# A change to a kernel

A Trainium2 kernel in raw Bass. Each change is traced through the code before it is run; then its result is given, and at the end why.

## The inputs

From the reference program:

~~~python
kernel_name = 'mk_seq_preln_d1_jaxref_r8_e315f4'
~~~

The reference program's inputs, by name, type and shape:

~~~text
L0_attn_x: float32 [1, 2048, 128]
L0_attn_W_in: float32 [576, 128]
L0_attn_dw_weight: float32 [256, 4]
L0_attn_dw_bias: float32 [256]
L0_attn_W_bc: float32 [4096, 256]
L0_attn_W_out: float32 [128, 256]
L0_attn_skip: float32 [256]
L0_attn_A_log: float32 [32, 32]
L0_attn_dt_bias: float32 [32]
L0_ffn_W1: float32 [512, 128]
L0_ffn_b1: float32 [512]
L0_ffn_W2: float32 [128, 512]
L0_ffn_b2: float32 [128]
L0_ffn_scale: float32 []
~~~

## The kernel

This version passes the check below. Parts that the changes do not touch are left out, as marked.

~~~python
from contextlib import ExitStack
import numpy as np
# ... lines 3 to 8 stand in the diff
T = 2048
DM = 128
DI = 256
NH = 32
NS = 32
DH = DI // NH
KC = 4
FF = 512
L = 32
TB = 256
NB = T // TB
CH = TB // L
G = NH // 4
GC = G * CH
HG = GC // 2
TT = T // P
NQ = 4
# ... lines 26 to 28 left out
DT_MIN, DT_MAX, K_MAX = 1e-4, 0.1, 0.5
FG = 4
# ... lines 31 to 38 stand in the diff
        w_bc = sb("w_bc", [P, 2, NQ * NH * NS])
        w_out = sb("w_out", [P, 2, DM])
        conv_w = sb("conv_w", [P, 2, KC])
# ... lines 42 to 49 stand in the diff
        one = sb("one", [P, 1])
        a_exp = sb("a_exp", [P, NS])
        ln_stats = sb("ln_stats", [P, TT, 6])
        ln_mv = sb("ln_mv", [P, TT, 2])
        ln_rstd = sb("ln_rstd", [P, TT])
        xnT = sb("xnT", [P, T])
        x1 = xnT[:, :].rearrange("p (i d) -> p i d", d=DM)
# ... lines 57 to 63 stand in the diff
        alpha = sb("alpha", [P, GC, L])
        rec_t = sb("rec_t", [P, 2, 2, HG])
        Z = sb("Z", [P, 2, GC, L + 1])
        S = sb("S", [P, 2, GC, L + 1])
        E = sb("E", [P, 2, GC, L])
        C = sb("C", [P, 2, GC, L])
        psi_end = sb("psi_end", [P, 2, 2, G, CH])
# ... lines 71 to 89 stand in the diff
        wv = w_bc[:, :, :].rearrange("p a b -> p (a b)")
        w1 = wv[:, 0:FF]
# ... lines 92 to 100 left out
        ps = ctx.enter_context(nc.psum_tensor("ps", [P, 8, 512], F32))
        psf = ps[:, :, :].rearrange("p b c -> p (b c)")
        def slot(gh):
            return psf[:, 1024 * gh:1024 * gh + 1024]
        def slot3(gh):
            return slot(gh).rearrange("p (a l) -> p a l", l=L)
# ... lines 107 to 110 left out
        pro = sem("pro")
        pro_act = sem("pro_act")
        pro_pe = sem("pro_pe")
        x4_stored = sem("x4_stored")
        x4_ready = sem("x4_ready")
        coef_mm = sem("coef_mm")
        d_out = sem("d_out")
# ... lines 118 to 121 left out
        coef_used = sem("coef_used")
        rec_m = sem("rec_m")
        rec_a = sem("rec_a")
        val_mm = sem("val_mm")
        vr_ready = sem("vr_ready")
        gate_ready = sem("gate_ready")
# ... lines 128 to 132 left out
        sq_ready = sem("sq_ready")
        raw_ready = sem("raw_ready")
# ... lines 135 to 143 stand in the diff
        ub_ready = sem("ub_ready")
        begun = sem("begun")
        clearing = sem("clearing")
# ... lines 147 to 152 stand in the diff
        vb_ready = sem("vb_ready")
        y_mm = sem("y_mm")
        yg_step = sem("yg_step")
        out_mm = sem("out_mm")
        x1_ready = sem("x1_ready")
# ... lines 158 to 163 left out
        h_ready = sem("h_ready")
        o_mm = sem("o_mm")
# ... lines 166 to 179 stand in the diff
        @block.sync
        def _(sp):
            sp.dma_start(xin, a["x"].rearrange("(i p) d -> p i d", p=P)).then_inc(x_loaded, 16)
            for dst, src in loads:
# ... lines 184 to 188 left out
            for half in range(2):
                sp.dma_start(w_bc[:, half, :], a["w_bc"][half]).then_inc(w_loaded, 16)
            xtiles = a["x"].rearrange("(b i p) d -> b p i d", i=2, p=P)
            x4_dram = a["x4"]
            sp.wait_ge(pro_act, PRO_ACT)
# ... lines 194 to 209 stand in the diff
            sp.dma_start(b2b, a["b2"].partition_broadcast(P)).then_inc(ffn_w, 16)
            sp.dma_start(b1, a["b1"]).then_inc(ffn_w, 16)
            sp.dma_start(scale, a["scale"].partition_broadcast(P)).then_inc(ffn_w, 16)
            sp.wait_ge(fv, FV_XN)
            sp.dma_start(lt[0:1, :].rearrange("o (t d) -> o t d", d=DM), xn2[1:17, 0, :]).then_inc(lt_moved, 16)
            yd = a["y"].rearrange("(i p) d -> p i d", p=P)
            for f in range(FG):
                sp.wait_ge(o_step, 2 * (f + 1))
                sp.dma_start(yd[:, 4 * f:4 * f + 4, :], yout[:, 4 * f:4 * f + 4, :]).then_inc(stored, 16)
# ... lines 219 to 241 stand in the diff
                        mm = pe.matmul(ps[:, 6 + k, TB * half:TB * half + TB], w_in[:, col:col + P],
                                       xnT[:, bass.ts(b, TB)], start=True, stop=True)
                    mm.then_inc(val_mm, 1)
            def bc_products(b):
                def sums(k):
                    q, gh = k // 2, k % 2
                    pe.wait_ge(sq_ready, 8 * b + k + 1)
                    for g4 in range(4):
                        g = 4 * gh + g4
                        mm = pe.matmul(ps[32 * q:32 * q + 32, 4, 0:TB], band[:, 28 - 4 * g:60 - 4 * g],
# ... lines 252 to 259 stand in the diff
                    if k >= 2:
                        pe.wait_ge(raw_ready, 8 * b + k - 1)
                    for g4 in range(4):
                        col = (q * G + 4 * gh + g4) * P
                        for half in range(2):
                            mm = pe.matmul(slot(gh)[:, TB * g4:TB * g4 + TB], w_bc[:, half, col:col + P],
                                           V[:, half, :], start=(half == 0), stop=(half == 1))
                    mm.then_inc(w_mm, 1)
                    if k >= 1:
# ... lines 269 to 323 stand in the diff
                        gc = g * CH + c
                        out = ps[32 * (g % 4):32 * (g % 4) + 32, 4, (g // 4) * TB + c * L:(g // 4) * TB + c * L + L]
                        pe.matmul(out, ub[:, gc, :], GM[:, gc, :], start=True, stop=False)
                        pe.matmul(out, vb[:, c % 2, 0, g, :], C[:, 0, gc, :], start=False, stop=False)
                        mm = pe.matmul(out, vb[:, c % 2, 1, g, :], C[:, 1, gc, :], start=False, stop=True)
                    mm.then_inc(y_mm, 1)
                pe.wait_ge(yg_step, 3 * b + 3)
                for i in range(2):
                    for half in range(2):
                        mm = pe.matmul(ps[:, 5, DM * i:DM * i + DM], YG[:, half, P * i:P * i + P], w_out[:, half, :],
# ... lines 334 to 339 left out
            for i in range(TT):
                pe.wait_ge(pro_act, 1 + i // 4 + 1)
                mm = pe.matmul(psf[:, 2048 + 64 * i:2048 + 64 * i + 64], xnT[:, P * i:P * i + P],
                               w_in[:, 2 * DI:], start=True, stop=True)
            mm.then_inc(pro_pe, 1)
            pe.wait_ge(pro, PRO_PAR)
            for i in range(TT):
# ... lines 347 to 366 stand in the diff
                pe.transpose(psf[:, DM * i:DM * i + DM], xn2[:, i, :], ident[:, :]).then_inc(fp, 1)
            pe.wait_ge(lt_moved, 16)
            pe.wait_ge(x1_ready, NB + 1)
# ... lines 370 to 373 left out
            for q in range(4):
                for r in range(4):
                    mm = pe.matmul(ps[:, 5, DM * q + 32 * r:DM * q + 32 * r + 32], token(10 + 2 * r),
# ... lines 377 to 387 left out
            def back(f):
                pe.wait_ge(h_ready, 4 * f + 4)
                if f >= 2:
                    pe.wait_ge(o_step, 2 * f - 3)
                for i in range(4):
                    for hb in range(4):
                        mm = pe.matmul(ps[:, 4 + f % 2, DM * i:DM * i + DM], hT[:, f % 2, hb, P * i:P * i + P],
                                       w2[:, hb, :], start=(hb == 0), stop=(hb == 3))
                mm.then_inc(o_mm, 1)
            hidden(0)
            for f in range(FG):
                if f + 1 < FG:
                    hidden(f + 1)
# ... lines 401 to 412 stand in the diff
                act.activation(pi[:, :, 1:], bt[:, :, 1:], ACT.Exp, scale=-1.0).then_inc(pi_ready, 1)
            def front(b):
# ... lines 415 to 423 left out
                for half in range(2):
                    act.activation(V[:, half, :], YG[:, half, :], ACT.Silu,
                                   bias=conv_b[:, half:half + 1]).then_inc(v_ready, 1)
                for k in range(8):
                    q, gh = k // 2, k % 2
                    act.wait_ge(w_mm, 8 * b + k + 1)
                    if k >= 2:
                        act.wait_ge(nrm_mm, 8 * b + k - 1)
                    act.activation(sq[:, k % 2, :], slot(gh), ACT.Square).then_inc(sq_ready, 1)
# ... lines 433 to 459 stand in the diff
            for k in range(4):
                act.wait_ge(pro_pe, 4 * k + 4)
                act.activation(xnT[:, 512 * k:512 * k + 512], ps[:, k, :], ACT.Copy).then_inc(pro_act, 1)
            act.wait_ge(w_loaded, 16 * NLOAD)
# ... lines 464 to 481 stand in the diff
                act.wait_ge(fp, 4 * k + 4)
                act.activation(xn2T[:, 512 * k:512 * k + 512], ps[:, k, :], ACT.Copy).then_inc(fa, 1)
            for k in range(4 * FG):
# ... lines 485 to 488 left out
                act.activation(hT[:, f % 2, hb, :], ps[:, 6 + k % 2, :], ACT.Gelu,
# ... lines 490 to 517 stand in the diff
            pool.memset(S[:, 0, :, 0:1], 0.0).then_inc(zeroed, 1)
            pool.memset(S[:, 1, :, 0:1], 1.0).then_inc(zeroed, 1)
# ... lines 520 to 555 stand in the diff
                        for gh in range(2):
                            r = slice(HG * gh, HG * gh + HG)
                            if n:
                                dve.wait_ge(rec_a, REC * b + n - 2 + gh + 1)
                            m = coefs[:, r].unsqueeze(1).broadcast_to([P, 2, HG])
                            dve.tensor_tensor(rec_t[:, gh], m, src[:, :, r], ALU.mult).then_inc(rec_m, 1)
                        for gh in range(2):
                            r = slice(HG * gh, HG * gh + HG)
                            dve.wait_ge(rec_m, REC * b + n + gh + 1)
                            dve.tensor_tensor(dst[:, :, r, k + 1], dst[:, :, r, k], rec_t[:, gh],
                                              ALU.add if i else ALU.subtract).then_inc(rec_a, 1)
            def convolution(b):
# ... lines 568 to 571 left out
                for k in range(1, KC):
                    for half in range(2):
                        dve.wait_ge(conv_step, 8 * b + 2 * (k - 1) + half + 1)
                        dve.scalar_tensor_tensor(out=YG[:, half, :], in0=VR[:, half, k:k + TB],
                                                 scalar=conv_w[:, half, k:k + 1], in1=YG[:, half, :],
                                                 op0=ALU.mult, op1=ALU.add).then_inc(conv_step, 1)
                dve.wait_ge(conv_step, 8 * b + 8)
                dve.tensor_copy(VR[:, :, 0:KC - 1], VR[:, :, TB:]).then_inc(tail_ready, 1)
                dve.wait_ge(v_ready, 2 * b + 2)
                dve.transpose(VT[:, :].rearrange("p a b c -> p (a b c)"),
# ... lines 582 to 633 stand in the diff
                    dve.scalar_tensor_tensor(out=YG[:, half, :], in0=V[:, half, :], scalar=skip[:, half:half + 1],
                                             in1=ps[:, 4, TB * half:TB * half + TB], op0=ALU.mult,
                                             op1=ALU.add).then_inc(yg_step, 1)
                dve.wait_ge(yg_step, 3 * b + 2)
                dve.tensor_tensor(YG[:, :, :], YG[:, :, :], GS[:, :, :], ALU.mult).then_inc(yg_step, 1)
# ... lines 639 to 643 left out
            def link(ins):
                count[0] += 1
                ins.then_inc(pro, 1)
                dve.wait_ge(pro, count[0])
# ... lines 648 to 686 left out
            link(dve.tensor_copy(dt_again, dt))
            link(dve.tensor_tensor(dt2, dt, dt, ALU.mult))
            link(dve.tensor_scalar(w, w, 1.0, None, ALU.add))
# ... lines 690 to 730 stand in the diff
            dve.wait_ge(fv, 4)
            for i in range(TT):
                dve.tensor_scalar(xn2[:, i, :], x1[:, i, :], ln_mv[:, i, 0:1], ln_rstd[:, i:i + 1],
                                  ALU.subtract, ALU.mult).then_inc(fv, 1)
# ... lines 735 to 740 left out
            dve.tensor_tensor(x1, x1, b2b.unsqueeze(1).broadcast_to([P, TT, DM]), ALU.add).then_inc(fv, 1)
            dve.wait_ge(fv, FV_XN + 3)
            for f in range(FG):
                dve.wait_ge(o_mm, f + 1)
# ... lines 745 to 751 stand in the diff
    import numpy as _np
# ... lines 753 to 760 left out
    rows = _np.arange(P)
    cols = _np.arange(NH * NS)
    arrays = {
        "x": f["L0_attn_x"].reshape(T, DM), "w_in": win, "w_bc": wbc,
# ... lines 765 to 770 stand in the diff
        "band": (_np.arange(60)[None, :] == 28 + rows[:, None] // NS).astype(_np.float32),
        "ident": _np.eye(P, dtype=_np.float32),
        "causal": (rows[:, None] % L <= _np.arange(L)[None, :]).astype(_np.float32),
    }
    nc = _bacc.Bacc("TRN2", target_bir_lowering=False, num_devices=1)
    args, feed = {}, {}
    for name, shape in _SHAPES.items():
        arr = _np.ascontiguousarray(arrays[name])
        assert arr.shape == shape, (name, arr.shape, shape)
# ... lines 780 to 785 stand in the diff
    return r.results[0]["out_y"].reshape(1, T, DM)
~~~

## The check

Each version is built for the chip and then run in the instruction-level simulator with its race detector on. The run must end, and the outputs must be finite and agree with the reference within bounds. A version can fail by a data race, a semaphore race, a deadlock, NaN or inf, wrong values, a read of memory that it has not written, or a refusal by the build. The simulator fills memory that was never written with NaN and refuses most reads of bytes that still belong to an earlier tile.

## Change 1, to the kernel above

~~~diff
--- before.py
+++ after.py
@@ -3,6 +3,7 @@
 import concourse.bass as bass
 from concourse import mybir
 F32 = mybir.dt.float32
+BF16 = mybir.dt.bfloat16
 ALU = mybir.AluOpType
 ACT = mybir.ActivationFunctionType
 P = 128
@@ -31,8 +32,8 @@
 FT = T // FG
 def mixer_kernel(nc, a):
     with ExitStack() as ctx:
-        def sb(name, shape):
-            return ctx.enter_context(nc.sbuf_tensor(name, shape, F32))
+        def sb(name, shape, dt=F32):
+            return ctx.enter_context(nc.sbuf_tensor(name, shape, dt))
         def sem(name):
             return ctx.enter_context(nc.semaphore(name))
         w_in = sb("w_in", [P, 2 * DI + 2 * NH])
@@ -42,8 +43,9 @@
         conv_b = sb("conv_b", [P, 2])
         skip = sb("skip", [P, 2])
         dt_bias = sb("dt_bias", [P, NH])
-        sel = sb("sel", [P, NH * NS])
+        sel3 = sb("sel3", [3 * NH, NH * NS], BF16)
         coef = sb("coef", [P, NH * NS])
+        a_ch = sb("a_ch", [P, G])
         band = sb("band", [P, 60])
         ident = sb("ident", [P, P])
         causal = sb("causal", [P, L])
@@ -57,7 +59,12 @@
         x4 = sb("x4", [P, TB])
         xt = sb("xt", [P, 2, DM])
         raw = sb("raw", [P, NQ, GC, L])
+        x4b = sb("x4b", [3 * NH, TB], BF16)
         rt = sb("rt", [P, TB])
+        rt_hi = sb("rt_hi", [P, TB], BF16)
+        rt_mid = sb("rt_mid", [P, TB], BF16)
+        rt_lo = sb("rt_lo", [P, TB], BF16)
+        rt3 = sb("rt3", [3 * NH, NQ, TB], BF16)
         pd = sb("pd", [P, GC, L + 1])
         pi = sb("pi", [P, GC, L + 1])
         bt = sb("bt", [P, GC, L + 1])
@@ -71,19 +78,26 @@
         VR = sb("VR", [P, 2, TB + KC - 1])
         V = sb("V", [P, 2, TB])
         GS = sb("GS", [P, 2, TB])
-        VT = sb("VT", [P, 2, CH, L])
         YG = sb("YG", [P, 2, TB])
-        kin = sb("kin", [P, GC, 2, DH])
-        st = sb("st", [P, 2, 2, G, DH])
+        carry = sb("carry", [P, 2, G, DH])
         st_t = sb("st_t", [P, 2, G, DH])
         st_z = sb("st_z", [P, 2, G, DH])
         st_s = sb("st_s", [P, 2, G, DH])
         vb = sb("vb", [P, 2, 2, G, 4 * DH])
+        VT = YG[:, :, :].rearrange("p a (c l) -> p a c l", l=L)
+        raw_flat = raw[:, :].rearrange("p q a l -> p q (a l)")
+        kraw = [raw_flat[:, 0, 1024 * gh:1024 * gh + 512].rearrange("p (a m) -> p a m", m=4 * DH) for gh in range(2)]
+        kin = raw_flat[:, 2, 0:1024].rearrange("p (c k g d) -> p c k g d", c=CH, k=2, g=G)
+        hist = raw_flat[:, 3, 0:1024].rearrange("p (c k g d) -> p c k g d", c=CH, k=2, g=G)
+        st = [carry] + [hist[:, c] for c in range(1, CH)] + [carry]
         GM = raw[:, 0]
         ub = raw[:, 1]
         ET = raw[:, 2:4]
         sq = C[:, 0].rearrange("p a b -> p (a b)").rearrange("p (k c) -> p k c", k=2)
         xT4 = raw[:, 0].rearrange("p a b -> p (a b)")
+        xres = raw[:, 2].rearrange("p a b -> p (a b)")
+        xsplit = [raw[:, 1].rearrange("p a b -> p (a b)").bitcast(BF16)[:, T * k:T * k + T] for k in range(2)]
+        xsplit.append(raw[:, 3].rearrange("p a b -> p (a b)").bitcast(BF16)[:, 0:T])
         xin = E[:, 0].rearrange("p a b -> p (a b)").rearrange("p (i d) -> p i d", d=DM)
         par = C[:, :].rearrange("p a b c -> p (a b c)")[:, 0:TT * 4 * NH].rearrange("p (i k h) -> p i k h", k=4, h=NH)
         tmpf = C[:, :].rearrange("p a b c -> p (a b c)")[:, 2048:4096].rearrange("p (k i h) -> p k i h", k=4, h=NH)
@@ -135,9 +149,11 @@
         nrm_mm = sem("nrm_mm")
         root = sem("root")
         rt_step = sem("rt_step")
+        rt3_ready = sem("rt3_ready")
         r_mm = sem("r_mm")
         normed = sem("normed")
         ec = sem("ec")
+        ec_pool = sem("ec_pool")
         et_ready = sem("et_ready")
         psi_ready = sem("psi_ready")
         ub_zero = sem("ub_zero")
@@ -147,6 +163,7 @@
         g_mm = sem("g_mm")
         gm_ready = sem("gm_ready")
         k_mm = sem("k_mm")
+        kraw_ready = sem("kraw_ready")
         kin_ready = sem("kin_ready")
         st_step = sem("st_step")
         st_ready = sem("st_ready")
@@ -166,14 +183,16 @@
         o_step = sem("o_step")
         stored = sem("stored")
         REC = 2 * 2 * L
-        EC = 13
+        EC = 22
+        RT = 7
         PRO_XN = 2 * TT + 2 + 1
         PRO_EXP = 2 * TT + 2 + TT + 3
-        PRO_PAR = PRO_EXP + 22
-        PRO_ACT = 1 + 4 + 2 + 4
+        PRO_PAR = PRO_EXP + 21
+        PRO_SPLIT = PRO_PAR + 4
+        PRO_ACT = 1 + 4 + 3 + 4
         FV_XN = 4 + TT
         block = ctx.enter_context(nc.Block())
-        loads = [(w_in, a["w_in"]), (sel, a["sel"]), (band, a["band"]), (ident, a["ident"]),
+        loads = [(w_in, a["w_in"]), (coef, a["sel"]), (a_ch, a["A_ch"]), (band, a["band"]), (ident, a["ident"]),
                  (causal, a["causal"]), (conv_w, a["conv_w"]), (conv_b, a["conv_b"]), (skip, a["skip"]),
                  (w_out, a["w_out"])]
         NLOAD = len(loads) + 7
@@ -194,16 +213,31 @@
             sp.dma_start(x4_dram, xT4).then_inc(x4_stored, 16)
             sp.wait_ge(x4_stored, 16)
             x4_blocks = x4_dram.rearrange("p (b t) -> b p t", t=TB)
+            for k in range(3):
+                if k == 0:
+                    sp.wait_ge(pro, PRO_SPLIT)
+                sp.dma_start(a["x4b"][NH * k:NH * k + NH, :], xsplit[k][0:NH, :]).then_inc(x4_stored, 16)
+            sp.wait_ge(x4_stored, 64)
+            x4b_blocks = a["x4b"].rearrange("p (b t) -> b p t", t=TB)
             def block_rows(b):
                 sp.dma_start(x4[:, :], x4_blocks[b]).then_inc(x4_ready, 16)
+                sp.dma_start(x4b[:, :], x4b_blocks[b]).then_inc(x4_ready, 16)
                 sp.wait_ge(x_loaded, 16)
                 sp.wait_ge(x1_ready, b + 1)
                 sp.dma_start(xt[:, :, :], xtiles[b]).then_inc(xt_loaded, 16)
+            def scale_rows(b):
+                for k, part in enumerate((rt_hi, rt_mid, rt_lo)):
+                    sp.wait_ge(rt_step, RT * b + (4, 6, 7)[k])
+                    for q in range(NQ):
+                        sp.dma_start(rt3[NH * k:NH * k + NH, q, :],
+                                     part[NH * q:NH * q + NH, :]).then_inc(rt3_ready, 16)
             block_rows(0)
+            scale_rows(0)
             with sp.Fori(1, NB) as b:
-                sp.wait_ge(x4_stored, 16)
-                sp.wait_ge(rt_step, 3 * b)
+                sp.wait_ge(x4_stored, 64)
+                sp.wait_ge(coef_used, 10 * b)
                 block_rows(b)
+                scale_rows(b)
             sp.wait_ge(w_mm, 8 * NB)
             sp.dma_start(w1, a["w1"]).then_inc(ffn_w, 16)
             sp.dma_start(w2, a["w2"]).then_inc(ffn_w, 16)
@@ -219,23 +253,25 @@
             sp.wait_ge(stored, 16 * FG)
         @block.tensor
         def _(pe):
-            def coefficients(b):
-                pe.wait_ge(x4_ready, 16 * b + 16)
-                for kind, rows in enumerate((slice(64, 128), slice(32, 64), slice(0, 32))):
-                    for gh in range(2):
-                        if kind == 0:
-                            pe.wait_ge(normed, 8 * b)
-                        elif kind == 1:
-                            pe.wait_ge(d_out, 2 * b + gh + 1)
-                        else:
-                            pe.wait_ge(coef_used, 4 * b + gh + 1)
-                        for g4 in range(4):
-                            g = 4 * gh + g4
-                            mm = pe.matmul(slot(gh)[:, TB * g4:TB * g4 + TB], coef[rows, P * g:P * g + P],
-                                           x4[rows, :], start=True, stop=True)
-                        mm.then_inc(coef_mm, 1)
+            def d_rows(b):
+                pe.wait_ge(x4_ready, 32 * b + 32)
+                pe.wait_ge(normed, 8 * b)
+                for gh in range(2):
+                    for g4 in range(4):
+                        g = 4 * gh + g4
+                        mm = pe.matmul(slot(gh)[:, TB * g4:TB * g4 + TB], coef[:, P * g:P * g + P], x4[:, :],
+                                       start=True, stop=True)
+                    mm.then_inc(coef_mm, 1)
+            def dt_rows(b):
+                for gh in range(2):
+                    pe.wait_ge(d_out, 2 * b + gh + 1)
+                    for g4 in range(4):
+                        g = 4 * gh + g4
+                        mm = pe.matmul(slot(gh)[:, TB * g4:TB * g4 + TB], sel3[:, P * g:P * g + P], x4b[:, :],
+                                       start=True, stop=True)
+                    mm.then_inc(coef_mm, 1)
             def value_gate(b):
-                pe.wait_ge(gm_ready, 4 * b)
+                pe.wait_ge(gm_ready, 8 * b)
                 for k in range(2):
                     for half in range(2):
                         col = DI * k + P * half
@@ -252,8 +288,7 @@
                                        sq[:, k % 2, TB * g4:TB * g4 + TB], start=(g == 0), stop=(g == G - 1))
                     mm.then_inc(nrm_mm, 1)
                 pe.wait_ge(v_ready, 2 * b + 2)
-                pe.wait_ge(kin_ready, 4 * b)
-                pe.wait_ge(coef_used, 4 * b + 4)
+                pe.wait_ge(coef_used, 10 * b + 10)
                 pe.wait_ge(yg_step, 3 * b)
                 for k in range(8):
                     q, gh = k // 2, k % 2
@@ -269,55 +304,56 @@
                         sums(k - 1)
                 sums(7)
             def scales(b):
-                pe.wait_ge(rt_step, 3 * b + 3)
                 pe.wait_ge(raw_ready, 8 * b + 8)
+                pe.wait_ge(rt3_ready, 192 * (b + 1))
                 for k in range(8):
-                    q, gh = k // 2, k % 2
+                    gh, q = k // 4, k % 4
                     if k >= 2:
                         pe.wait_ge(normed, 8 * b + k - 1)
                     for g4 in range(4):
                         g = 4 * gh + g4
-                        mm = pe.matmul(slot(gh)[:, TB * g4:TB * g4 + TB], sel[32 * q:32 * q + 32, P * g:P * g + P],
-                                       rt[32 * q:32 * q + 32, :], start=True, stop=True)
+                        mm = pe.matmul(slot(k % 2)[:, TB * g4:TB * g4 + TB], sel3[:, P * g:P * g + P], rt3[:, q, :],
+                                       start=True, stop=True)
                     mm.then_inc(r_mm, 1)
-            def scores(b):
-                pe.wait_ge(ec, EC * b + EC)
-                pe.wait_ge(root, b + 1)
-                pe.wait_ge(x1_ready, b + 1)
-                pe.wait_ge(vr_ready, b + 1)
-                pe.wait_ge(gate_ready, b + 1)
+            def scores(b, gh):
+                pe.wait_ge(ec, EC * b + 11 * gh + 11)
+                pe.wait_ge(ec_pool, 6 * b + 3 * gh + 3)
+                pe.wait_ge(kraw_ready, 2 * b + gh + 1)
+                if gh == 0:
+                    pe.wait_ge(x1_ready, b + 1)
+                    pe.wait_ge(vr_ready, b + 1)
+                    pe.wait_ge(gate_ready, b + 1)
+                else:
+                    pe.wait_ge(gm_ready, 8 * b + 4)
                 pe.sem_inc(begun, 1)
-                for m in range(GC // 4):
+                for m in range(HG // 4):
                     for r in range(4):
                         for comp in range(2):
                             for j in range(4):
                                 bank = (j + r) % 4
-                                gc = (GC // 4) * bank + m
+                                gc = HG * gh + (HG // 4) * bank + m
                                 rows = slice(32 * j, 32 * j + 32)
                                 mm = pe.matmul(ps[rows, 4 + bank, L * m:L * m + L], E[rows, comp, gc, :],
                                                C[rows, comp, gc, :], start=(comp == 0), stop=(comp == 1))
                 mm.then_inc(g_mm, 1)
-            def chunk_inputs(b, last):
-                if last:
-                    pe.wait_ge(normed, 8 * b + 8)
+            def chunk_inputs(b, gh):
+                pe.wait_ge(et_ready, 4 * b + 2 * gh + 2)
+                pe.wait_ge(ub_ready, 32 * b + 16 * gh + 16)
+                if gh == 0:
+                    pe.wait_ge(root, b + 1)
                 else:
-                    pe.wait_ge(coef_used, 4 * b + 8)
-                pe.wait_ge(et_ready, 2 * b + 2)
-                pe.wait_ge(ub_ready, 16 * b + 16)
+                    pe.wait_ge(gm_ready, 8 * b + 4)
                 pe.sem_inc(begun, 1)
-                for m in range(GC // 4):
-                    for r in range(4):
-                        for comp in range(2):
-                            for j in range(4):
-                                bank = (j + r) % 4
-                                gc = (GC // 4) * bank + m
-                                rows = slice(32 * j, 32 * j + 32)
-                                col = 2 * DH * m + DH * comp
-                                mm = pe.matmul(ps[rows, bank, col:col + DH], ET[rows, comp, gc, :],
-                                               ub[rows, gc, DH * j:DH * j + DH], start=True, stop=True)
+                for c in range(CH):
+                    for comp in range(2):
+                        for g4 in range(4):
+                            gc = (4 * gh + g4) * CH + c
+                            col = 4 * DH * (2 * c + comp)
+                            mm = pe.matmul(ps[32 * g4:32 * g4 + 32, 4, col:col + 4 * DH], ET[:, comp, gc, :],
+                                           ub[:, gc, :], start=True, stop=True)
                 mm.then_inc(k_mm, 1)
             def outputs(b):
-                pe.wait_ge(gm_ready, 4 * b + 4)
+                pe.wait_ge(gm_ready, 8 * b + 8)
                 for c in range(CH):
                     pe.wait_ge(vb_ready, 32 * b + 4 * c + 5)
                     for g in range(G):
@@ -347,20 +383,25 @@
                 mm = pe.transpose(psf[:, P * i:P * i + P], par[:, i].rearrange("p k h -> p (k h)"), ident[:, :])
             mm.then_inc(pro_pe, 1)
             pe.wait_ge(pro_act, PRO_ACT)
-            coefficients(0)
+            d_rows(0)
+            dt_rows(0)
             value_gate(0)
             bc_products(0)
             scales(0)
             with pe.Fori(1, NB) as b:
-                coefficients(b)
-                scores(b - 1)
-                chunk_inputs(b - 1, False)
+                d_rows(b)
+                chunk_inputs(b - 1, 0)
+                scores(b - 1, 0)
+                dt_rows(b)
+                chunk_inputs(b - 1, 1)
+                scores(b - 1, 1)
                 outputs(b - 1)
                 value_gate(b)
                 bc_products(b)
                 scales(b)
-            scores(NB - 1)
-            chunk_inputs(NB - 1, True)
+            for gh in range(2):
+                chunk_inputs(NB - 1, gh)
+                scores(NB - 1, gh)
             outputs(NB - 1)
             for i in range(TT):
                 pe.wait_ge(fv, 4 + i + 1)
@@ -401,12 +442,13 @@
                 back(f)
         @block.scalar
         def _(act):
-            def coefficients(b):
+            def d_copies(b):
                 for gh in range(2):
-                    act.wait_ge(coef_mm, 6 * b + gh + 1)
+                    act.wait_ge(coef_mm, 4 * b + gh + 1)
                     if gh == 0:
                         act.wait_ge(rec_a, REC * b)
                     act.activation(bt[:, HG * gh:HG * gh + HG, 1:], slot3(gh), ACT.Copy).then_inc(d_out, 1)
+            def inverse_products(b):
                 act.wait_ge(pd_ready, b + 1)
                 act.activation(bt[:, :, 1:], pd[:, :, 1:], ACT.Ln).then_inc(ln_ready, 1)
                 act.wait_ge(ln_ready, b + 1)
@@ -433,27 +475,34 @@
                     act.activation(raw[:, q, HG * gh:HG * gh + HG, :], slot3(gh), ACT.Copy).then_inc(raw_ready, 1)
                 act.wait_ge(nrm_mm, 8 * b + 8)
                 act.activation(rt[:, :], ps[:, 4, 0:TB], ACT.Sqrt).then_inc(root, 1)
-            def values(b):
-                act.wait_ge(ub_zero, b + 1)
+            def values(b, gh):
+                act.wait_ge(ub_zero, 2 * b + gh + 1)
                 act.wait_ge(vt_ready, b + 1)
-                ubv = ub.rearrange("p (e f c) m -> p e f c m", e=2, f=4)
                 for j in range(4):
                     for g4 in range(4):
-                        act.activation(ubv[32 * j:32 * j + 32, :, g4, :, DH * j:DH * j + DH],
-                                       VT[32 * g4:32 * g4 + 32, :, :, DH * j:DH * j + DH],
+                        gc = (4 * gh + g4) * CH
+                        act.activation(ub[32 * j:32 * j + 32, gc:gc + CH, DH * j:DH * j + DH],
+                                       VT[32 * g4:32 * g4 + 32, gh, :, DH * j:DH * j + DH],
                                        ACT.Copy).then_inc(ub_ready, 1)
-            def back(b):
-                act.wait_ge(k_mm, b + 1)
-                for i in range(4):
-                    act.activation(kin[:, 16 * i:16 * i + 16].rearrange("p a c d -> p (a c d)"), ps[:, i, 0:256],
-                                   ACT.Copy).then_inc(kin_ready, 1)
+            def input_copy(b, gh):
+                act.wait_ge(k_mm, 2 * b + gh + 1)
+                act.activation(kraw[gh], ps[:, 4, :].rearrange("p (a m) -> p a m", m=4 * DH),
+                               ACT.Copy).then_inc(kraw_ready, 1)
+            def input_moves(b, gh):
+                act.wait_ge(kraw_ready, 2 * b + gh + 1)
+                for j in range(4):
+                    for g4 in range(4):
+                        act.activation(kin[32 * j:32 * j + 32, :, :, 4 * gh + g4, :].rearrange("p c k d -> p (c k) d"),
+                                       kraw[gh][32 * g4:32 * g4 + 32, :, DH * j:DH * j + DH],
+                                       ACT.Copy).then_inc(kin_ready, 1)
+            def spread_states(b):
                 for c in range(CH):
                     act.wait_ge(st_ready, 16 * b + 2 * c + 1)
                     if c >= 2:
                         act.wait_ge(y_mm, 8 * b + c - 1)
                     for j in range(4):
                         rows = slice(32 * j, 32 * j + 32)
-                        act.activation(vb[rows, c % 2, :, :, DH * j:DH * j + DH], st[rows, c % 2],
+                        act.activation(vb[rows, c % 2, :, :, DH * j:DH * j + DH], st[c][rows],
                                        ACT.Copy).then_inc(vb_ready, 1)
             act.wait_ge(pro, 2 * TT + 1)
             act.activation(ln_rstd[:, :], ln_mv[:, :, 1], ACT.Sqrt).then_inc(pro_act, 1)
@@ -464,18 +513,31 @@
             act.wait_ge(pro, PRO_EXP)
             act.activation(tmpf[:, 0:2], tmpf[:, 2:4], ACT.Exp).then_inc(pro_act, 1)
             act.activation(a_exp[:, :], a_exp[:, :], ACT.Exp).then_inc(pro_act, 1)
+            act.activation(a_ch[:, :], a_ch[:, :], ACT.Exp).then_inc(pro_act, 1)
             act.wait_ge(pro_pe, TT + 2)
             for k in range(4):
                 act.activation(xT4[:, 512 * k:512 * k + 512], ps[:, k, :], ACT.Copy).then_inc(pro_act, 1)
-            coefficients(0)
+            d_copies(0)
+            inverse_products(0)
             front(0)
-            values(0)
+            values(0, 0)
             with act.Fori(1, NB) as b:
-                coefficients(b)
-                back(b - 1)
+                d_copies(b)
+                input_copy(b - 1, 0)
+                input_moves(b - 1, 0)
+                values(b - 1, 1)
+                inverse_products(b)
+                input_copy(b - 1, 1)
+                input_moves(b - 1, 1)
+                spread_states(b - 1)
                 front(b)
-                values(b)
-            back(NB - 1)
+                values(b, 0)
+            input_copy(NB - 1, 0)
+            input_moves(NB - 1, 0)
+            values(NB - 1, 1)
+            input_copy(NB - 1, 1)
+            input_moves(NB - 1, 1)
+            spread_states(NB - 1)
             act.wait_ge(fv, 2)
             act.activation(ln_rstd[:, :], ln_mv[:, :, 1], ACT.Sqrt).then_inc(fa, 1)
             for k in range(FG):
@@ -490,28 +552,35 @@
                                bias=b1[:, hb:hb + 1]).then_inc(h_ready, 1)
         @block.gpsimd
         def _(pool):
-            def clear_values(b):
-                pool.wait_ge(ec, EC * b + EC)
+            def sums(b, gh):
+                r = slice(HG * gh, HG * gh + HG)
+                pool.wait_ge(ec, EC * b + 11 * gh + 4)
+                pool.tensor_tensor(E[:, 1, r], C[:, 0, r], E[:, 1, r], ALU.subtract).then_inc(ec_pool, 1)
+                pool.wait_ge(ec, EC * b + 11 * gh + 6)
+                pool.tensor_tensor(E[:, 0, r], E[:, 0, r], C[:, 1, r], ALU.subtract).then_inc(ec_pool, 1)
+                pool.wait_ge(ec, EC * b + 11 * gh + 9)
+                pool.tensor_tensor(C[:, 0, r], C[:, 0, r], raw[:, 0, r], ALU.add).then_inc(ec_pool, 1)
+                pool.wait_ge(ec, EC * b + 11 * gh + 11)
                 pool.sem_inc(clearing, 1)
-                pool.memset(ub, 0.0).then_inc(ub_zero, 1)
+                pool.memset(ub[:, r], 0.0).then_inc(ub_zero, 1)
             def states(b):
-                pool.wait_ge(kin_ready, 4 * b + 4)
+                pool.wait_ge(kin_ready, 32 * b + 32)
                 pool.wait_ge(psi_ready, 2 * b + 2)
-                kv = kin[:, :].rearrange("p (g c) k d -> p c k g d", c=CH)
                 for c in range(CH):
                     pool.wait_ge(st_ready, 16 * b + 2 * c + 1)
-                    pool.tensor_tensor(st_t[:, :], st[:, c % 2], kv[:, c], ALU.add).then_inc(st_step, 1)
+                    pool.tensor_tensor(st_t[:, :], st[c][:, :], kin[:, c], ALU.add).then_inc(st_step, 1)
                     pool.wait_ge(st_step, 24 * b + 3 * c + 1)
                     for i, dst in enumerate((st_z, st_s)):
                         m = psi_end[:, i, :, :, c].unsqueeze(3).broadcast_to([P, 2, G, DH])
                         pool.tensor_tensor(dst[:, :], st_t[:, :], m, ALU.mult).then_inc(st_step, 1)
-                    pool.wait_ge(vb_ready, 32 * b + 4 * c + 1)
+                    if c == CH - 1:
+                        pool.wait_ge(vb_ready, 32 * b + 5)
                     for i, src in enumerate((st_z, st_s)):
                         pool.wait_ge(st_step, 24 * b + 3 * c + 2 + i)
-                        pool.tensor_tensor(st[:, (c + 1) % 2, i], src[:, 0], src[:, 1], ALU.add).then_inc(st_ready, 1)
+                        pool.tensor_tensor(st[c + 1][:, i], src[:, 0], src[:, 1], ALU.add).then_inc(st_ready, 1)
             pool.memset(bt[:, :, 0:1], 0.0).then_inc(zeroed, 1)
             pool.memset(VR[:, :, 0:KC - 1], 0.0).then_inc(zeroed, 1)
-            pool.memset(st[:, :], 0.0).then_inc(st_ready, 1)
+            pool.memset(carry[:, :], 0.0).then_inc(st_ready, 1)
             pool.memset(vb[:, :], 0.0).then_inc(vb_ready, 1)
             pool.memset(Z[:, 0, :, 0:1], 1.0).then_inc(zeroed, 1)
             pool.memset(Z[:, 1, :, 0:1], 0.0).then_inc(zeroed, 1)
@@ -520,36 +589,42 @@
             pool.memset(one[:, :], 1.0).then_inc(zeroed, 1)
             pool.wait_ge(zeroed, 7)
             pool.wait_ge(pro_act, PRO_ACT)
-            clear_values(0)
+            for gh in range(2):
+                sums(0, gh)
             with pool.Fori(1, NB) as b:
                 states(b - 1)
-                clear_values(b)
+                for gh in range(2):
+                    sums(b, gh)
             states(NB - 1)
         @block.vector
         def _(dve):
-            def coefficients(b):
+            def coefficients(b, between):
                 dve.wait_ge(d_out, 2 * b + 2)
-                dve.wait_ge(ec, EC * b)
                 dve.tensor_tensor_scan(pd[:, :, :].rearrange("p a l -> p (a l)"), bt[:, :, :].rearrange("p a l -> p (a l)"),
                                        one[:, 0:1].broadcast_to([P, GC * (L + 1)]), 1.0, ALU.mult, ALU.max
                                        ).then_inc(pd_ready, 1)
+                between()
                 dve.wait_ge(pi_ready, b + 1)
                 dve.tensor_tensor(bt[:, :, 1:], pd[:, :, 1:], pi[:, :, 1:], ALU.mult).then_inc(newton, 1)
-                for gh in range(2):
-                    r = slice(HG * gh, HG * gh + HG)
-                    dve.wait_ge(coef_mm, 6 * b + 3 + gh)
-                    dve.tensor_tensor(alpha[:, r], slot3(gh), pd[:, r, 0:L], ALU.mult).then_inc(coef_used, 1)
+                for g in range(G):
+                    r = slice(CH * g, CH * g + CH)
+                    if g % 4 == 0:
+                        dve.wait_ge(coef_mm, 4 * b + 3 + g // 4)
+                    dve.scalar_tensor_tensor(out=alpha[:, r], in0=slot3(g // 4)[:, CH * (g % 4):CH * (g % 4) + CH],
+                                             scalar=a_ch[:, g:g + 1], in1=pd[:, r, 0:L], op0=ALU.mult,
+                                             op1=ALU.mult).then_inc(coef_used, 1)
                 dve.wait_ge(newton, 2 * b + 1)
                 dve.scalar_tensor_tensor(out=pi[:, :, 1:], in0=bt[:, :, 1:], scalar=2.0, in1=pi[:, :, 1:],
                                          op0=ALU.subtract, op1=ALU.mult, reverse0=True).then_inc(newton, 1)
                 dve.wait_ge(newton, 2 * b + 2)
                 for gh in range(2):
                     r = slice(HG * gh, HG * gh + HG)
-                    dve.wait_ge(coef_mm, 6 * b + 5 + gh)
                     dve.tensor_tensor(bt[:, r, 1:], slot3(gh), pi[:, r, 1:], ALU.mult).then_inc(coef_used, 1)
-            def recursion(b):
-                dve.wait_ge(coef_used, 4 * b + 4)
+            def recursion(b, between):
+                dve.wait_ge(coef_used, 10 * b + 10)
                 for k in range(L):
+                    if k == 8:
+                        between()
                     for i, (coefs, src, dst) in enumerate(((alpha[:, :, k], S[:, :, :, k], Z),
                                                            (bt[:, :, k + 1], Z[:, :, :, k + 1], S))):
                         n = 4 * k + 2 * i
@@ -582,52 +657,67 @@
                               V[:, :, :].rearrange("p a b -> p (a b)")).then_inc(vt_ready, 1)
             def row_scales(b):
                 dve.wait_ge(root, b + 1)
-                dve.wait_ge(x4_ready, 16 * b + 16)
+                dve.wait_ge(x4_ready, 32 * b + 32)
+                n = RT * b
                 dve.tensor_scalar(rt[:, :], rt[:, :], NORM_EPS, None, ALU.add).then_inc(rt_step, 1)
-                dve.wait_ge(rt_step, 3 * b + 1)
+                dve.wait_ge(rt_step, n + 1)
                 dve.reciprocal(rt[:, :], rt[:, :]).then_inc(rt_step, 1)
-                dve.wait_ge(rt_step, 3 * b + 2)
+                dve.wait_ge(rt_step, n + 2)
                 dve.tensor_tensor(rt[0:64, :], rt[0:64, :], x4[0:64, :], ALU.mult).then_inc(rt_step, 1)
-            def chunk_operands(b):
-                for k in range(8):
-                    q, gh = k // 2, k % 2
-                    r = slice(HG * gh, HG * gh + HG)
-                    dve.wait_ge(r_mm, 8 * b + k + 1)
-                    dve.tensor_tensor(raw[:, q, r], raw[:, q, r], slot3(gh), ALU.mult).then_inc(normed, 1)
-                def step(out, x, y, op, after=0):
-                    dve.wait_ge(ec, EC * b + after)
+                dve.wait_ge(rt_step, n + 3)
+                dve.wait_ge(r_mm, 8 * b)
+                dve.tensor_copy(rt_hi[:, :], rt[:, :]).then_inc(rt_step, 1)
+                dve.wait_ge(rt_step, n + 4)
+                dve.tensor_tensor(rt[:, :], rt[:, :], rt_hi[:, :], ALU.subtract).then_inc(rt_step, 1)
+                dve.wait_ge(rt_step, n + 5)
+                dve.tensor_copy(rt_mid[:, :], rt[:, :]).then_inc(rt_step, 1)
+                dve.wait_ge(rt_step, n + 6)
+                dve.tensor_tensor(rt_lo[:, :], rt[:, :], rt_mid[:, :], ALU.subtract).then_inc(rt_step, 1)
+            def chunk_operands(b, gh):
+                r = slice(HG * gh, HG * gh + HG)
+                for q in range(4):
+                    dve.wait_ge(r_mm, 8 * b + 4 * gh + q + 1)
+                    dve.tensor_tensor(raw[:, q, r], raw[:, q, r], slot3(q % 2), ALU.mult).then_inc(normed, 1)
+                n, m = EC * b + 11 * gh, 6 * b + 3 * gh
+                def step(out, x, y, op=ALU.mult, after=0):
+                    if after:
+                        dve.wait_ge(ec, n + after)
                     dve.tensor_tensor(out, x, y, op).then_inc(ec, 1)
-                dve.wait_ge(normed, 8 * b + 8)
-                dve.wait_ge(rec_a, REC * b + REC)
-                bz, bx, cz, cx = (raw[:, q] for q in range(4))
-                step(bz, bz, pd[:, :, 0:L], ALU.mult)
-                step(cz, cz, pi[:, :, 1:], ALU.mult)
-                step(C[:, 0], bx, Z[:, 0, :, 1:], ALU.mult)
-                step(E[:, 0], bz, S[:, 1, :, 0:L], ALU.mult, 1)
-                step(E[:, 1], bz, S[:, 0, :, 0:L], ALU.mult, 1)
-                step(C[:, 1], bx, Z[:, 1, :, 1:], ALU.mult)
-                step(E[:, 1], C[:, 0], E[:, 1], ALU.subtract, 5)
-                step(E[:, 0], E[:, 0], C[:, 1], ALU.subtract, 6)
-                step(raw[:, 0], cx, S[:, 0, :, 1:], ALU.mult, 5)
-                step(C[:, 0], cz, Z[:, 0, :, 1:], ALU.mult, 7)
-                step(C[:, 1], cz, Z[:, 1, :, 1:], ALU.mult, 8)
-                step(raw[:, 1], cx, S[:, 1, :, 1:], ALU.mult, 6)
-                dve.wait_ge(ec, EC * b + 12)
-                dve.tensor_tensor(C[:, :].rearrange("p k a l -> p (k a l)"), C[:, :].rearrange("p k a l -> p (k a l)"),
-                                  raw[:, 0:2].rearrange("p k a l -> p (k a l)"), ALU.add).then_inc(ec, 1)
-                for comp in range(2):
-                    dve.transpose(ET[:, comp].rearrange("p a l -> p (a l)"),
-                                  E[:, comp].rearrange("p a l -> p (a l)")).then_inc(et_ready, 1)
-                dve.wait_ge(st_ready, 16 * b + 1)
-                pe2 = psi_end[:, :].rearrange("p i k g c -> p i k (g c)")
-                dve.tensor_tensor(pe2[:, 0], Z[:, :, :, L], pi[:, :, L].unsqueeze(1).broadcast_to([P, 2, GC]),
-                                  ALU.mult).then_inc(psi_ready, 1)
-                dve.tensor_copy(pe2[:, 1], S[:, :, :, L]).then_inc(psi_ready, 1)
-            def mask_scores(b):
-                dve.wait_ge(g_mm, b + 1)
+                bz, bx, cz, cx = (raw[:, q, r] for q in range(4))
+                p, q_, s_r, s_w = Z[:, 0, r, 1:], Z[:, 1, r, 1:], S[:, 0, r], S[:, 1, r]
+                if gh == 0:
+                    dve.wait_ge(rec_a, REC * b + REC)
+                dve.wait_ge(normed, 8 * b + 4 * gh + 4)
+                step(bz, bz, pd[:, r, 0:L])
+                step(cz, cz, pi[:, r, 1:])
+                step(C[:, 0, r], bx, p)
+                step(E[:, 1, r], bz, s_r[:, :, 0:L], after=1)
+                step(C[:, 1, r], bx, q_)
+                step(E[:, 0, r], bz, s_w[:, :, 0:L])
+                step(raw[:, 0, r], cx, s_r[:, :, 1:], after=6)
+                step(raw[:, 1, r], cx, s_w[:, :, 1:])
+                dve.wait_ge(ec_pool, m + 1)
+                step(C[:, 0, r], cz, p, after=2)
+                dve.wait_ge(ec_pool, m + 2)
+                step(C[:, 1, r], cz, q_)
+                for comp in (1, 0):
+                    dve.wait_ge(ec, n + 10)
+                    dve.transpose(ET[:, comp, r].rearrange("p a l -> p (a l)"),
+                                  E[:, comp, r].rearrange("p a l -> p (a l)")).then_inc(et_ready, 1)
+                step(C[:, 1, r], C[:, 1, r], raw[:, 1, r], ALU.add, after=10)
+                if gh == 1:
+                    dve.wait_ge(st_ready, 16 * b + 1)
+                    pe2 = psi_end[:, :].rearrange("p i k g c -> p i k (g c)")
+                    dve.tensor_tensor(pe2[:, 0], Z[:, :, :, L], pi[:, :, L].unsqueeze(1).broadcast_to([P, 2, GC]),
+                                      ALU.mult).then_inc(psi_ready, 1)
+                    dve.tensor_copy(pe2[:, 1], S[:, :, :, L]).then_inc(psi_ready, 1)
+            def mask_scores(b, gh):
+                dve.wait_ge(g_mm, 2 * b + gh + 1)
+                dve.wait_ge(kin_ready, 32 * b + 16 * gh + 16)
                 for i in range(4):
-                    dve.tensor_tensor(GM[:, 16 * i:16 * i + 16, :], ps[:, 4 + i, :].rearrange("p (a l) -> p a l", l=L),
-                                      causal[:, :].unsqueeze(1).broadcast_to([P, 16, L]), ALU.mult).then_inc(gm_ready, 1)
+                    gc = HG * gh + 8 * i
+                    dve.tensor_tensor(GM[:, gc:gc + 8, :], ps[:, 4 + i, 0:256].rearrange("p (a l) -> p a l", l=L),
+                                      causal[:, :].unsqueeze(1).broadcast_to([P, 8, L]), ALU.mult).then_inc(gm_ready, 1)
             def gated(b):
                 dve.wait_ge(y_mm, 8 * b + 8)
                 for half in range(2):
@@ -690,41 +780,47 @@
             link(dve.reciprocal(w, w))
             link(dve.tensor_tensor(w, w, dt, ALU.mult))
             link(dve.tensor_scalar(cc, w, K_MAX, 1.0, ALU.mult, ALU.add))
-            dve.wait_ge(pro_act, 1 + 4 + 2)
-            link(dve.tensor_copy(coef[0:32, :], sel[0:32, :]))
-            link(dve.tensor_copy(coef[96:128, :], sel[96:128, :]))
-            for r in (32, 64):
-                rows = slice(r, r + 32)
-                link(dve.tensor_tensor(coef[rows, :].rearrange("p (h n) -> p h n", n=NS),
-                                       sel[rows, :].rearrange("p (h n) -> p h n", n=NS),
-                                       a_exp[rows, :].unsqueeze(1).broadcast_to([32, NH, NS]), ALU.mult))
+            dve.wait_ge(pro_act, 1 + 4 + 3)
+            link(dve.tensor_copy(sel3[:, :], coef[0:96, :]))
+            link(dve.memset(coef[0:64, :], 0.0))
+            rows = slice(64, 96)
+            link(dve.tensor_tensor(coef[rows, :].rearrange("p (h n) -> p h n", n=NS),
+                                   coef[rows, :].rearrange("p (h n) -> p h n", n=NS),
+                                   a_exp[rows, :].unsqueeze(1).broadcast_to([32, NH, NS]), ALU.mult))
             assert count[0] == PRO_PAR, (count[0], PRO_PAR)
+            dve.wait_ge(pro_act, PRO_ACT)
+            link(dve.tensor_copy(xsplit[0][0:NH, :], xT4[0:NH, :]))
+            link(dve.tensor_tensor(xres[0:NH, :], xT4[0:NH, :], xsplit[0][0:NH, :], ALU.subtract))
+            link(dve.tensor_copy(xsplit[1][0:NH, :], xres[0:NH, :]))
+            link(dve.tensor_tensor(xsplit[2][0:NH, :], xres[0:NH, :], xsplit[1][0:NH, :], ALU.subtract))
             dve.wait_ge(zeroed, 7)
             dve.tensor_copy(VR[:, :, 0:KC - 1], VR[:, :, 0:KC - 1]).then_inc(tail_ready, 1)
             dve.sem_inc(x1_ready, 1)
-            coefficients(0)
-            recursion(0)
+            coefficients(0, lambda: None)
+            recursion(0, lambda: None)
             convolution(0)
             row_scales(0)
-            chunk_operands(0)
+            for gh in range(2):
+                chunk_operands(0, gh)
             with dve.Fori(1, NB) as b:
-                coefficients(b)
-                mask_scores(b - 1)
-                recursion(b)
+                coefficients(b, lambda: mask_scores(b - 1, 0))
+                recursion(b, lambda: mask_scores(b - 1, 1))
                 gated(b - 1)
                 convolution(b)
                 row_scales(b)
-                chunk_operands(b)
-            mask_scores(NB - 1)
+                for gh in range(2):
+                    chunk_operands(b, gh)
+            for gh in range(2):
+                mask_scores(NB - 1, gh)
             gated(NB - 1)
             dve.wait_ge(x1_ready, NB + 1)
             for i in range(TT):
                 ins = dve.bn_stats(ln_stats[:, i, :], x1[:, i, :])
                 ins.then_inc(pro, 1)
             for i in range(TT):
-                dve.wait_ge(pro, PRO_PAR + i + 1)
+                dve.wait_ge(pro, PRO_SPLIT + i + 1)
                 dve.bn_aggr(ln_mv[:, i, :], ln_stats[:, i, :]).then_inc(pro, 1)
-            dve.wait_ge(pro, PRO_PAR + 2 * TT)
+            dve.wait_ge(pro, PRO_SPLIT + 2 * TT)
             dve.tensor_scalar(ln_mv[:, :, 1], ln_mv[:, :, 1], LN_EPS, None, ALU.add).then_inc(fv, 2)
             dve.wait_ge(fa, 1)
             dve.reciprocal(ln_rstd[:, :], ln_rstd[:, :]).then_inc(fv, 2)
@@ -745,7 +841,7 @@
                 dve.tensor_tensor(yout[:, 4 * f:4 * f + 4, :], ps[:, 4 + f % 2, :].rearrange("p (i d) -> p i d", d=DM),
                                   x1[:, 4 * f:4 * f + 4, :], ALU.add).then_inc(o_step, 2)
 _SHAPES = {"x": (T, DM), "w_in": (DM, 2 * DI + 2 * NH), "w_bc": (2, P, NQ * NH * NS), "w_out": (P, 2, DM),
-           "conv_w": (P, 2, KC), "conv_b": (P, 2), "skip": (P, 2), "dt_bias": (NH,), "A_log": (NH, NS),
+           "conv_w": (P, 2, KC), "conv_b": (P, 2), "skip": (P, 2), "dt_bias": (NH,), "A_log": (NH, NS), "A_ch": (P, G),
            "w1": (DM, FF), "w2": (P, 4, DM), "b1": (P, 4), "b2": (DM,), "scale": (1,),
            "sel": (P, NH * NS), "band": (P, 60), "ident": (P, P), "causal": (P, L)}
 def kernel(**inputs):
@@ -765,6 +861,7 @@
         "w_out": f["L0_attn_W_out"].T.reshape(2, P, DM).swapaxes(0, 1),
         "conv_w": halves(f["L0_attn_dw_weight"]), "conv_b": halves(f["L0_attn_dw_bias"]),
         "skip": halves(f["L0_attn_skip"]), "dt_bias": f["L0_attn_dt_bias"], "A_log": f["L0_attn_A_log"],
+        "A_ch": f["L0_attn_A_log"].reshape(G, P).T,
         "w1": f["L0_ffn_W1"].T, "w2": f["L0_ffn_W2"].T.reshape(4, P, DM).swapaxes(0, 1),
         "b1": f["L0_ffn_b1"].reshape(4, P).T, "b2": f["L0_ffn_b2"], "scale": f["L0_ffn_scale"].reshape(1),
         "sel": (rows[:, None] % NH == cols[None, :] // NS).astype(_np.float32),
@@ -780,6 +877,7 @@
         feed[f"in_{name}"] = arr
         args[name] = nc.dram_tensor(f"in_{name}", shape, F32, kind="ExternalInput").ap()
     args["x4"] = nc.dram_tensor("x4_scratch", (P, T), F32, kind="Internal").ap()
+    args["x4b"] = nc.dram_tensor("x4b_scratch", (3 * NH, T), BF16, kind="Internal").ap()
     args["y"] = nc.dram_tensor("out_y", (T, DM), F32, kind="ExternalOutput").ap()
     mixer_kernel(nc, args)
     r = _run(nc, [feed], core_ids=[0])
~~~

### Trace

1. Hunks in order, as edits only.
 - BF16 and a `dt` argument; `sel` becomes bf16 `sel3` [96,1024]; `a_ch`, `x4b`, `rt_hi/mid/lo`, `rt3` and `carry` are new.
 - `VT` now aliases `YG`. `kraw`, `kin` and `hist` alias `raw` quarters 0, 2 and 3. `xres` and `xsplit` alias `raw`.
 - Semaphores `rt3_ready`, `ec_pool`, `kraw_ready` are new; EC=22, RT=7, PRO_* change.
 - SP: three `x4b` stores, `scale_rows`, new loop waits.
 - PE: `d_rows`/`dt_rows`, bf16 `scales`, `scores` and `chunk_inputs` split by `gh`, inputs now in bank 4.
 - ACT: `d_copies`, `inverse_products`, `values`, `input_copy`, `input_moves`, `spread_states`.
 - Pool: `sums`, half memsets, `states` over `hist`.
 - DVE: `between` hooks, A folded in through `a_ch`, three-way split of `rt`, halves in `chunk_operands` and `mask_scores`, prologue split; host arrays.

2. Space. Removed: `sel` 4096, `VT` 2048, `kin` 4096, `st` 1024 bytes. Added: `sel3` 2048, `x4b` 512, three rt parts 1536, `rt3` 2048, `carry` 512, `a_ch` 32. The total shrinks by 4576 bytes.

3. Prologue counts. `pro_act` is 1+4+3 before the transposes' copies and 12 after, equal to PRO_ACT. The coef part has 3 links instead of 4, so PRO_EXP+21 holds; four split links give PRO_SPLIT. `x4_stored` is 16, then 64 after three stores. The split reads `xT4` after PRO_ACT, and SP stores after PRO_SPLIT. The bf16 views occupy quarters 1 and 3, `xres` quarter 2: disjoint from `xT4` in quarter 0.

4. Values. `coef[0:64]` is zeroed, so the K=128 product in `d_rows` uses rows 64..127 as before. `A_log.reshape(G, P).T` gives channel P*g+p, matching column P*g+p of `sel`. Three bf16 pieces cover about 24 mantissa bits, and sel is 0/1, so products into fp32 PSUM stay accurate. Operands of each bf16 matmul are both bf16.

5. Does `rt3` get overwritten while PE reads it? DVE waits `r_mm, 8 * b` before writing `rt_hi`, and SP waits `RT * b + 4` before copying. Twelve DMAs give 192 per block, matching `192 * (b + 1)`. The `x4b` rewrite waits `coef_used, 10 * b`, and coef_used is 8+2 per block. Those close.

6. Chunk operands, b=0, gh=0. The ec steps are 8+2+1=11. Pool waits 4 (C0 from 3, E1 from 4), 6 (C1 from 5, E0 from 6), 9 (raw0 from 7, C0 from 9), then 11 before clearing `ub[:, r]`. DVE overwrites C0 after `ec_pool` m+1 and C1 after m+2. Transposes wait n+10: quarter 3 is last read at step 8, quarter 2 at step 10. Ordered.

7. Bank 4. `chunk_inputs(b,0)` waits `root`, so ACT's read of the norm is done; `scores` waits `kraw_ready`; the second half waits `gm_ready, 8 * b + 4`. `outputs` waits 8b+8. `scores` writes columns 0..255 of banks 4..7, and mask reads 0:256. The full-K input product is right because `ub` is block diagonal; `kraw` columns are (j,d), moved by `input_moves` to partitions 32j.

8. Deadlock, loop trip b=1. DVE scans after `d_copies(1)`, then masks half 0: PE needs `kraw_ready` 1, and ACT gives it before `inverse_products(1)`. ACT's `values(0,1)` needs ub_zero 2, given in Pool's prologue. `dt_rows(1)` precedes the second half; DVE then reaches mask half 1 at k=8 with kin_ready 32. Pool `states(0)` needs kin_ready 32 and psi_ready 2. No cycle appears.

9. The aliased halves of quarter 0: `kraw[0]` is written after k_mm; Pool's read of `raw[:, 0, r]` precedes its memset, whose `ub_zero` leads to ub_ready and k_mm. ACT and DVE then exchange through kin_ready before GM is written. `VT`: `values(b,1)` finishes before gated(b) writes YG, since y_mm depends on ub_ready.

10. `kin` and `hist` against ET. Both sit in gc 0..31 of quarters 2 and 3, which PE read in `chunk_inputs(b,0)`; ACT writes after that half's k_mm and Pool after kin_ready 32. The start of their lifetime is ordered.

11. The end of their lifetime: who proves Pool has finished reading `kin` and `hist` before ACT's `raw[:, q, HG * gh:...]` copies in `front(b)` overwrite them? For block b-1, c=7, Pool reads `st[7]`=`hist[:, 7]` (quarter 3, columns 896..1023) and `kin[:, 7]` (quarter 2, same columns). That read increments only `st_step`, on which only Pool waits. Its descendants are st_ready 16 and 17 of the block (b-1=0).

12. For c=7 ACT waits `st_ready, 16 * b + 2 * c + 1` = 15 for block 0. That value comes from c=6's second add, before the c=7 read. So `spread_states`, then vb_ready, y_mm, yg_step, v_ready and w_mm, all descend from 15. Reads of `kin[:, 6]` are covered by it; the c=7 reads are not.

13. Other routes from Pool: `st_ready, 16 * b + 1` = 17 for b=1 is waited on by DVE, in `chunk_operands` with gh==1, after the raw copies. `ub_zero` and `ec_pool` of block 1 are waited on after front(1) too. `coef_used, 10 * b + 10` is DVE's own. SP's waits (`x1_ready`, `rt_step`, `coef_used`) carry nothing of c=7. ACT's copies k=4 (quarter 2) and k=6 (quarter 3), gh=0, therefore write bytes of an unordered Pool read. Formerly `kin` and `st` were separate buffers, and ET's only readers were on PE.

14. Lines 415 to 423 of `front` and 568 to 571 and 639 to 643 on DVE are not printed; the printed waits supply no edge. In time the Pool read likely ends long before, so values would probably stay right, but an ordering-based detector reports it. The existing `st_ready` wait before `psi_end` guards the very same last Pool reads of another buffer, which fits such a detector.

15. Weighing: counts, values, space and progress hold. The one opening is Pool's c=7 read of `kin[:, 7]` and `hist[:, 7]` in block 0 against ACT's raw copies in front(1). The forecast is a data race, with a pass remaining possible if an unprinted line orders it or the detector goes by actual times.

Verdict before the run: it fails with a data race (chance of passing: 42 in 100).

### Result

The version failed with a data race.

~~~text
RaceCondition: Single-core race (core 0)
WRITE(raw) without proper synchronization with prior op READ(raw) which is Pool instruction #58, but this WRITE is only synchronized with Pool instructions through #57.
Prior Instruction I-3297 :  PL TensorTensor wait:S[st_ready]>=R[Pool_tmp_3294] out=[dt.float32@st_t_set:[[128, 128], [1, 128]]] in=[dt.float32@raw_set+7040:[[8192, 128], [1, 128]], dt.float32@raw_set+4992:[[8192, 128], [1, 128]]] op=AluOpType.add  update:S[st_step]++1
Current Instruction I-2938 : ACT Activation out=[dt.float32@raw_set+4096:[[8192, 128], [1, 1024]]] in=[dt.float32@ps_set:[[4096, 128], [1, 1024]], 0, 1, 0] func=ActivationFunctionType.Copy  update:S[raw_ready]++1
~~~

## Trying a fix

Steps 11 to 13 found this. Pool's c=7 add reads `raw_set+7040` (6144+896, `hist[:, 7]`) and `raw_set+4992` (4096+896, `kin[:, 7]`). ACT's copy at 4096..5119 is k=4 of `front`. A wait for `st_ready`, `16 * b + 1`, covers the read; likely aliases after the last block need it too.

~~~diff
--- before.py
+++ after.py
@@ -470,4 +470,6 @@
                     q, gh = k // 2, k % 2
                     act.wait_ge(w_mm, 8 * b + k + 1)
+                    if k == 4:
+                        act.wait_ge(st_ready, 16 * b + 1)
                     if k >= 2:
                         act.wait_ge(nrm_mm, 8 * b + k - 1)
@@ -814,4 +816,5 @@
                 mask_scores(NB - 1, gh)
             gated(NB - 1)
+            dve.wait_ge(st_ready, 16 * NB + 1)
             dve.wait_ge(x1_ready, NB + 1)
             for i in range(TT):
~~~

Count `16 * b + 1` includes both c=7 adds of the block before, which follow the racing read through `st_step`; for b=0 the carry memset supplies 1. Pool's `states` needs only `kin_ready`, `psi_ready` and `vb_ready` from work already issued, so neither wait closes a cycle, and later `st_ready` increments follow them. No space or count changes. A second race among the aliases of `raw`, or in lines left out, remains the main risk. Chance of passing: 77 in 100.

The patched version passed the check.

The run confirms that the added order closes the reported race; the patched version was not run on a chip. The ACT wait cures it and gives up overlap of `front` from k=4 with Pool's c=7 work. The DVE wait guesses at left-out aliases; no printed line needs it, and no run tested it alone. "needs only `kin_ready`, `psi_ready` and `vb_ready`" omits Pool's own `st_ready` and `st_step`; Pool raises both itself, so they close no cycle.

## Why change 1 failed

The deciding rule comes from the code and the Trainium skill's big-picture page: engines run independently and only semaphores order them, so a wait covers a read only if its count is produced after that read. Before the change, `kin` and `st` were separate buffers, so ACT's copies into `raw` met no Pool read of them. A chip has the same unordered read; whether timing ever exposes it is not run.

The trace in hindsight. The forecast was right. Steps 11 to 13 decided it, and they hold. Step 14 leaned on the unprinted parts of `front` and of DVE; the result settles that they hold no ordering edge for this pair. It also settles the doubt whether the detector goes by ordering or by times, since the write is reported for missing synchronization. The k=6 copy of quarter 3 against `hist[:, 7]` is the same gap, and the wait at k=4 in the patched version covers it.

To carry over. When separate buffers become views of one array that a later phase overwrites, find the last read of each view on every engine. Check that a semaphore value produced after that read orders the overwrite, by a direct wait or through a chain of waits on other engines. A value that the reader's loop produced one trip before its last read does not cover that read.
